# A change to a kernel

A Trainium2 kernel in Tile for eight cores. Each change is traced through the code before it is run; then its result is given, and at the end why.

## The inputs

From the reference program:

~~~python
kernel_name = 'mk_xattn_ffn_d1_seqx_r4_5dd2bf'
~~~

The reference program's inputs, by name, type and shape, before any split over the cores:

~~~text
x: bfloat16 [4, 1024, 256]
ctx_1024: bfloat16 [4, 154, 256]
L0_xattn_Wq: bfloat16 [256, 256]
L0_xattn_bq: bfloat16 [256]
L0_xattn_Wk: bfloat16 [256, 256]
L0_xattn_bk: bfloat16 [256]
L0_xattn_Wv: bfloat16 [256, 256]
L0_xattn_bv: bfloat16 [256]
L0_xattn_Wo: bfloat16 [256, 256]
L0_xattn_bo: bfloat16 [256]
L0_ffn_router_w: bfloat16 [256, 8]
L0_ffn_router_b: bfloat16 [8]
L0_ffn_expert_up: bfloat16 [8, 1024, 256]
L0_ffn_expert_down: bfloat16 [8, 256, 1024]
~~~

## The kernel

This version passes the check below.

~~~python
from concourse import bass, mybir
from concourse.replica_groups import CoreAddress, get_dma_mask_from_physical, logical_to_physical_core_id
BF = mybir.dt.bfloat16
F32 = mybir.dt.float32
F16 = mybir.dt.float16
I32 = mybir.dt.int32
U32 = mybir.dt.uint32
ACTF = mybir.ActivationFunctionType
ALU = mybir.AluOpType
AX = mybir.AxisListType
ENG = mybir.EngineType
GROUP = [list(range(8))]
T, D, H, S, E = 512, 256, 16, 154, 8
HT = 256
NS = 512
EPS = 1e-5
CORES = ("core_a", "core_b", "hbm")
def input_shard_spec():
    return {
        "x": (("core_a", "core_b"), "hbm", None),
        "ctx_1024": (("core_a", "core_b"), None, None),
        "L0_ffn_expert_up": (None, CORES, None),
        "L0_ffn_expert_down": (None, None, CORES),
    }
def kernel(tc, ins, outs):
    nc = tc.nc
    out = outs[0]
    V, A, P, G = nc.vector, nc.scalar, nc.tensor, nc.gpsimd
    with tc.sbuf_pool(name="sb", bufs=1) as sb, tc.psum_pool(name="ps", bufs=1) as ps:
        def b1(shape, dt, name):
            return ps.tile(shape, dt, tag="b1", bufs=4, name=name)
        def b2(shape, dt, name):
            return ps.tile(shape, dt, tag="b2", bufs=2, name=name)
        wall = sb.tile([128, 4, 8, 2, 512], BF, name="wall")
        obig = sb.tile([128, 8, 4, D], BF, name="obig")
        with tc.collective(replica_groups=GROUP, shared_outs=[wall[:], obig[:]], sems=7) as cc:
            with tc.manual_schedule(engines={ENG.PE, ENG.Activation, ENG.DVE, ENG.Pool, ENG.SP}):
                body(tc, nc, ins, out, V, A, P, G, sb, b1, b2, wall, obig, cc)
def body(tc, nc, ins, out, V, A, P, G, sb, b1, b2, wall, obig, cc):
    x = sb.tile([128, 4, D], BF, name="x")
    w4 = sb.tile([128, 4, 2, D], BF, name="w4")
    ctx = sb.tile([77, 2, D], BF, name="ctx")
    up = sb.tile([128, 8, D], BF, name="up")
    dn = sb.tile([128, 8, 2, 128], BF, name="dn")
    rows = sb.tile([128, 4, D], BF, name="rows")
    rw = sb.tile([128, 2, E], BF, name="rw")
    rb = sb.tile([128, E], BF, name="rb")
    ident = sb.tile([128, 128], BF, name="ident")
    ones = sb.tile([128, 128], BF, name="ones")
    avg = sb.tile([128, 128], BF, name="avg")
    m8 = sb.tile([128, 8], BF, name="m8")
    m2 = sb.tile([128, 4], BF, name="m2")
    tri = sb.tile([128, 128], BF, name="tri")
    warm = sb.tile([128, 512], BF, name="warm")
    iota = sb.tile([128, NS], F16, name="iota")
    e8 = sb.tile([128, E], F32, name="e8")
    cmin = sb.tile([1, 2, E], F32, name="cmin")
    epst = sb.tile([128, 1], F32, name="epst")
    shift = sb.tile([128, 1], F32, name="shift")
    nhalf = sb.tile([128, 2], F32, name="nhalf")
    econst = sb.tile([128, 1], F32, name="econst")
    cT = sb.tile([128, 2, S], BF, name="cT")
    ct4 = sb.tile([128, 2, 4, 32], BF, name="ct4")
    kT = sb.tile([128, 2, 160], BF, name="kT")
    va = sb.tile([128, H, 17], BF, name="va")
    vt = sb.tile([128, 4, 4, 17], BF, name="vt")
    yes = [sb.tile([128, 2, HT], BF, name="ye%d" % i) for i in range(2)]
    xgs = [sb.tile([128, 2, 768], BF, name="xg%d" % h) for h in range(2)]
    xv = ins["x"][0].rearrange("(n p) d -> p n d", p=128)
    upv = ins["L0_ffn_expert_up"].rearrange("e p d -> p e d")
    dnv = ins["L0_ffn_expert_down"].rearrange("e (p t) f -> p e t f", t=2)
    def load_w(eng, i, nm):
        eng.dma_start(out=w4[:, i], in_=ins["L0_xattn_" + nm].rearrange("(t p) d -> p t d", p=128))
    V.memset(rb[:], 0.0)
    nc.sync.dma_start(out=x[:, 0:2], in_=xv[:, 0:2])
    nc.scalar.dma_start(out=ctx[:], in_=ins["ctx_1024"][0].rearrange("(p t) d -> p t d", t=2))
    load_w(nc.scalar, 0, "Wk")
    load_w(nc.sync, 2, "Wq")
    nc.sync.dma_start(out=up[:, 0:4], in_=upv[:, 0:4])
    nc.sync.dma_start(out=dn[:, 0:4], in_=dnv[:, 0:4])
    load_w(nc.sync, 1, "Wv")
    nc.sync.dma_start(out=x[:, 2:4], in_=xv[:, 2:4])
    nc.sync.dma_start(out=up[:, 4:8], in_=upv[:, 4:8])
    nc.sync.dma_start(out=dn[:, 4:8], in_=dnv[:, 4:8])
    load_w(nc.sync, 3, "Wo")
    nc.sync.dma_start(out=rw[:], in_=ins["L0_ffn_router_w"].rearrange("(t p) e -> p t e", p=128))
    nc.sync.dma_start(out=rb[0:1], in_=ins["L0_ffn_router_b"].rearrange("(o d) -> o d", o=1))
    A.preload_act_table_set("natural_log_exp_and_others")
    V.memset(rows[:], 0.0)
    V.memset(ones[:], 1.0)
    V.memset(avg[:], 1.0 / 128)
    V.memset(warm[:], 0.0)
    V.memset(ident[:], 1.0)
    V.memset(m8[:], 1.0)
    V.memset(m2[:], 1.0)
    V.memset(tri[:], 1.0)
    V.memset(epst[:], EPS)
    V.memset(shift[:], -30.0)
    V.memset(nhalf[:], -0.5)
    V.memset(econst[:], 2.718281828459045)
    V.memset(cmin[:, 0], 1.0)
    V.memset(cmin[:, 1], 0.0)
    V.memset(kT[:], 0.0)
    V.memset(ct4[:], 0.0)
    V.memset(va[:, :, 16:17], 1.0)
    for i, nm in ((1, "bk"), (0, "bq"), (2, "bv"), (3, "bo")):
        G.dma_start(out=rows[0:1, i], in_=ins["L0_xattn_" + nm].rearrange("(o d) -> o d", o=1))
        if i == 0:
            G.affine_select(out=ident[:], in_=ident[:], compare_op=ALU.is_equal, fill=0.0, base=0,
                            pattern=[[-1, 128]], channel_multiplier=1)
    G.affine_select(out=m8[:], in_=m8[:], compare_op=ALU.is_ge, fill=0.0, base=0,
                    pattern=[[-16, 8]], channel_multiplier=1)
    G.affine_select(out=m8[:], in_=m8[:], compare_op=ALU.is_ge, fill=0.0, base=15,
                    pattern=[[16, 8]], channel_multiplier=-1)
    G.affine_select(out=m2[:], in_=m2[:], compare_op=ALU.is_ge, fill=0.0, base=0,
                    pattern=[[-32, 4]], channel_multiplier=1)
    G.affine_select(out=m2[:], in_=m2[:], compare_op=ALU.is_ge, fill=0.0, base=25,
                    pattern=[[32, 4]], channel_multiplier=-1)
    G.affine_select(out=tri[:], in_=tri[:], compare_op=ALU.is_gt, fill=0.0, base=0,
                    pattern=[[1, 128]], channel_multiplier=-1)
    G.iota(iota[:], pattern=[[1, NS]], base=0, channel_multiplier=0, allow_small_or_imprecise_dtypes=True)
    G.iota(e8[:], pattern=[[1, E]], base=0, channel_multiplier=0, allow_small_or_imprecise_dtypes=True)
    G.tensor_copy(out=vt[:, :, :, 16], in_=m2[:, None, :].to_broadcast([128, 4, 4]))
    def pads():
        for tl in xgs:
            G.memset(tl[:, :, NS:768], 0.0)
        for tl in yes:
            G.memset(tl[:], 0.0)
    wT = sb.tile([128, 4, 2, D], BF, name="wT")
    bcol = sb.tile([128, 4], F32, name="bcol")
    bob = sb.tile([128, 2, 128], BF, name="bob")
    km = sb.tile([128, 2, 8, 128], BF, name="km")
    kt = sb.tile([128, 2, 8, 32], BF, name="kt")
    xT = sb.tile([128, 4, 2, 128], BF, name="xT")
    qT = sb.tile([128, 2, T], BF, name="qT")
    x1 = sb.tile([128, 4, D], F32, name="x1")
    xb = sb.tile([128, 4, D], BF, name="xb")
    lg = sb.tile([128, 4, E], F32, name="lg")
    ob = sb.tile([128, 4, D], BF, name="ob")
    wmine = sb.tile([128, 4, 2, 512], BF, name="wmine")
    hs = [{"ks": (2 * h, 2 * h + 1), "h": h} for h in range(2)]
    def tl(h, shape, dt, nm):
        t_ = sb.tile(shape, dt, name="%s%d" % (nm, h))
        hs[h][nm] = t_
        return t_
    def weight_T(i, copy, ps=b1):
        pt = ps([128, 2, D], BF, "pt")
        for di in range(2):
            for do in range(2):
                P.transpose(pt[:, di, do * 128:(do + 1) * 128], w4[:, i, do, di * 128:(di + 1) * 128], ident[:])
        copy(out=wT[:, i], in_=pt[:])
    def bias_cols(i, dst, copy=V.tensor_copy, wide=None):
        pb = b1([128, 2], F32, "pb")
        for t in range(2):
            P.matmul(pb[:, t:t + 1], lhsT=rows[:, i, t * 128:(t + 1) * 128], rhs=ones[:, 0:1], start=True, stop=True)
        copy(out=dst, in_=pb[:, :, None].to_broadcast([128, 2, wide]) if wide else pb[:])
    def ln_stats(h, src, nm):
        st, mv = tl(h, [128, 2, 6], F32, nm + "st"), tl(h, [128, 2, 2], F32, nm)
        for i, k in enumerate(hs[h]["ks"]):
            V.bn_stats(out=st[:, i], in_=src[:, k])
        for i in range(2):
            V.bn_aggr(out=mv[:, i], in_=st[:, i])
    def rstd1(h):
        rs = tl(h, [128, 2], F32, "rs1")
        if h == 0:
            A.activation(out=rs[:], in_=hs[h]["l1"][:, :, 1], func=ACTF.Ln, bias=epst[:])
            A.activation(out=rs[:], in_=rs[:], func=ACTF.Exp, scale=-0.5)
        else:
            G.tensor_scalar(out=rs[:], in0=hs[h]["l1"][:, :, 1], scalar1=EPS, scalar2=None, op0=ALU.add)
            G.tensor_tensor(out=rs[:], in0=rs[:], in1=nhalf[:], op=ALU.pow)
    def normal(h, eng, src, dst, mv, rs):
        for i, k in enumerate(hs[h]["ks"]):
            eng.tensor_scalar(out=dst[:, k], in0=src[:, k], scalar1=mv[:, i, 0:1], scalar2=rs[:, i:i + 1],
                              op0=ALU.subtract, op1=ALU.mult)
    xn = sb.tile([128, 4, D], BF, name="xn")
    def xn_T(h, copy):
        xnT = tl(h, [128, 2, HT], BF, "xnT")
        pt = b1([128, 2, HT], BF, "pt")
        for i, k in enumerate(hs[h]["ks"]):
            for d in range(2):
                P.transpose(pt[:, d, i * 128:(i + 1) * 128], xn[:, k, d * 128:(d + 1) * 128], ident[:])
        copy(out=xnT[:], in_=pt[:])
    def q_mm(h):
        pq = hs[h]["pq"] = b1([128, 2, HT], F32, "pq")
        for t in range(2):
            for d in range(2):
                P.matmul(pq[:, t], lhsT=wT[:, 2, d, t * 128:(t + 1) * 128], rhs=hs[h]["xnT"][:, d],
                         start=d == 0, stop=d == 1)
    def q_out(h, t, act):
        qs = slice(h * HT, (h + 1) * HT)
        pq = hs[h]["pq"][:, t]
        if act:
            A.activation(out=qT[:, t, qs], in_=pq, func=ACTF.Identity, bias=bcol[:, t:t + 1])
        else:
            V.tensor_scalar(out=qT[:, t, qs], in0=pq, scalar1=bcol[:, t:t + 1], scalar2=None, op0=ALU.add)
    def mask_keys(eng, t, g):
        hsl = slice(4 * g, 4 * g + 4)
        eng.tensor_tensor(out=km[:, t, hsl], in0=kT[:, t, None, 0:128].to_broadcast([128, 4, 128]),
                          in1=m8[:, hsl, None].to_broadcast([128, 4, 128]), op=ALU.mult)
    def mask_tail(eng, t):
        eng.tensor_tensor(out=kt[:, t], in0=kT[:, t, None, 128:160].to_broadcast([128, 8, 32]),
                          in1=m8[:, :, None].to_broadcast([128, 8, 32]), op=ALU.mult)
    def chunk_T(c, copy, ps=b1):
        pt = ps([128, 2, 512], BF, "pt")
        for j in range(2):
            e = 2 * c + j
            for b in range(2):
                P.transpose(pt[:, j, b * 128:(b + 1) * 128], up[:, e, b * 128:(b + 1) * 128], ident[:])
                P.transpose(pt[:, j, 256 + b * 128:384 + b * 128], dn[:, e, b], ident[:])
        hs[0]["chunk"] = pt
        if copy:
            chunk_out(c, copy)
    def chunk_out(c, copy):
        for j in range(2) if c == 0 else (slice(0, 2),):
            copy(out=wmine[:, c, j], in_=hs[0]["chunk"][:, j])
    def chunk_send(c):
        inc = cc.remote_dma_broadcast_einops(
            wall[:, c].rearrange("p r e f -> p r (e f)"), wmine[:, c].rearrange("p e f -> p (e f)"),
            remote_sem=cc.sems[c], repeat="R p f -> S p R f")
        cc.wait_inc(cc.sems[c], inc, acquire=[wall[:, c]])
    def raw_T(h, copy):
        pt = b1([128, 2, 2, 128], BF, "pt")
        for i in range(2):
            for d in range(2):
                P.transpose(pt[:, i, d], x[:, 2 * h + i, d * 128:(d + 1) * 128], ident[:])
        copy(out=xT[:, 2 * h:2 * h + 2], in_=pt[:])
    def values():
        pv = b1([128, 2, D], F32, "pv")
        for i in range(2):
            for d in range(2):
                P.matmul(pv[:, i], lhsT=cT[:, d, 0:128] if i == 0 else ct4[:, d].rearrange("p a b -> p (a b)"),
                         rhs=wT[:, 1, d], start=d == 0, stop=False)
            P.matmul(pv[:, i], lhsT=ones[:], rhs=rows[:, 2], start=False, stop=True)
        V.tensor_copy(out=va[:, :, 0:16], in_=pv[:, 0].rearrange("p (h d) -> p h d", h=H))
        V.tensor_tensor(out=vt[:, :, :, 0:16], in0=pv[:, 1].rearrange("p (g h d) -> p g h d", g=4, h=4),
                        in1=m2[:, None, :, None].to_broadcast([128, 4, 4, 16]), op=ALU.mult)
    def score_pre(h):
        hs[h]["psc"] = b2([128, 4, HT], F32, "psc")
        return hs[h]["psc"][:, 0:2].rearrange("p a b -> p (a b)")
    def score(h, u, now=True):
        psc = hs[h].pop("psc", None) or b2([128, 4, HT], F32, "psc")
        for j in range(4):
            if u < 4:
                t = u // 2
                lhsT = km[:, t, (4 * u + j) % 8]
            else:
                t = j // 2
                lhsT = kt[:, t, 4 * (j % 2):4 * (j % 2) + 4].rearrange("p a b -> p (a b)")
            P.matmul(psc[:, j], lhsT=lhsT, rhs=qT[:, t, h * HT:(h + 1) * HT], start=True, stop=True)
        hs[h]["psc", u] = psc
        if now:
            score_exp(h, u)
    def score_exp(h, u):
        psc = hs[h]["psc", u]
        pe = sb.tile([128, 4, HT], BF, tag="pe", bufs=5, name="pe")
        A.activation(out=pe[:], in_=psc[:], func=ACTF.Exp, bias=shift[:], scale=0.25)
        hs[h]["pe", u] = pe
    def attend(h, u, pavs=None, lhs=None, tiles=(0, 1)):
        if "pav" not in hs[h]:
            hs[h]["pav"] = [b1([128, H, 17], F32, "pav%d" % k) for k in range(2)]
        for k in range(2):
            for j in range(4):
                if u < 4:
                    o, rhs = hs[h]["pav"][k][:, 4 * u + j, :], va[:, 4 * u + j, :]
                else:
                    o, rhs = hs[h]["pav"][k][:, 4 * j:4 * j + 4, :], vt[:, j]
                P.matmul(o, lhsT=hs[h]["pe", u][:, j, k * 128:(k + 1) * 128], rhs=rhs, start=u == 0 and j == 0,
                         stop=(u == 4 and j == 3), skip_group_check=True)
    def norm_sums(h, k):
        if k == 0:
            tl(h, [128, 2, H], F32, "rl")
        V.reciprocal(out=hs[h]["rl"][:, k], in_=hs[h]["pav"][k][:, :, 16])
    def sum_check(h):
        rc, ok = tl(h, [128, 2, H], F32, "rc"), tl(h, [128, 2, H], BF, "ok")
        V.tensor_scalar(out=rc[:], in0=hs[h]["rl"][:], scalar1=1e-20, scalar2=1e30, op0=ALU.max, op1=ALU.min)
        V.tensor_tensor(out=ok[:], in0=rc[:], in1=hs[h]["rl"][:], op=ALU.is_equal)
    def sum_flag(h):
        pf = b1([128, 2 * H], F32, "pf")
        P.matmul(pf[:], lhsT=ones[:], rhs=hs[h]["ok"][:].rearrange("p k h -> p (k h)"), start=True, stop=True)
        fl = tl(h, [1, 1], I32, "fl")
        with nc.allow_low_precision(reason="a count of at most 4096 is exact"):
            V.tensor_reduce(out=fl[:], in_=pf[0:1], axis=AX.X, op=ALU.add)
    def unless_safe(h, gelu):
        good = nc.values_load(hs[h]["fl"][:], engines=[ENG.PE, ENG.Activation, ENG.DVE], min_val=0,
                              max_val=256 * H, skip_runtime_bounds_check_because="a count of at most 4096 rows")
        with tc.If(good < 256 * H, preferred_fallthrough_block=False):
            if gelu:
                A.preload_act_table_set("natural_log_exp_and_others")
            for i in range(2):
                attend_max(h, i)
                post_pre(h, i)
                post_mm(h, i)
            for i in range(2):
                post_stats(h, i)
            post_aggr(h)
            A.activation(out=hs[h]["rs2"][:], in_=hs[h]["l2"][:, :, 1], func=ACTF.Ln, bias=epst[:])
            A.activation(out=hs[h]["rs2"][:], in_=hs[h]["rs2"][:], func=ACTF.Exp, scale=-0.5)
            post_copy(h, V.tensor_copy)
            if gelu:
                A.preload_act_table_set("gelu_and_others")
    def attend_max(h, i):
        tok = slice((2 * h + i) * 128, (2 * h + i + 1) * 128)
        for c in range(2):
            for g in range(2):
                pm = b1([128, 4, 128], F32, "pm")
                P.matmul(pm[:], lhsT=qT[:, c, tok], rhs=km[:, c, 4 * g:4 * g + 4], start=True, stop=True)
                A.copy(out=sm[:, 4 * g:4 * g + 4, 0:128], in_=pm[:])
            pm = b1([128, 8, 32], F32, "pm")
            P.matmul(pm[:], lhsT=qT[:, c, tok], rhs=kt[:, c], start=True, stop=True)
            A.copy(out=sm[:, :, 128:S], in_=pm[:, :, 0:26])
            V.tensor_reduce(out=mx[:], in_=sm[:], axis=AX.X, op=ALU.max)
            V.tensor_tensor(out=sm[:], in0=sm[:], in1=mx[:, :, None].to_broadcast([128, 8, S]), op=ALU.subtract)
            V.memset(et[:], 0.0)
            A.activation(out=em[:], in_=sm[:, :, 0:128], func=ACTF.Exp, scale=0.25)
            A.activation(out=et[:, :, 0:26], in_=sm[:, :, 128:S], func=ACTF.Exp, scale=0.25)
            pT = b1([128, 8, 128], BF, "pm")
            for j in range(8):
                P.transpose(pT[:, j], em[:, j], ident[:])
            V.tensor_copy(out=eT[:, 0:8], in_=pT[:])
            pT = b1([128, 2, 128], BF, "pm")
            for j in range(2):
                P.transpose(pT[:, j], et[:, 4 * j:4 * j + 4].rearrange("p a b -> p (a b)"), ident[:])
            V.tensor_copy(out=eT[:, 8:10], in_=pT[:])
            pa = b1([128, 8, 17], F32, "pm")
            for j in range(8):
                P.matmul(pa[:, j], lhsT=eT[:, j], rhs=va[:, 8 * c + j], start=j == 0, stop=False, skip_group_check=True)
            for j in range(2):
                P.matmul(pa[:, 4 * j:4 * j + 4], lhsT=eT[:, 8 + j], rhs=vt[:, 2 * c + j], start=False, stop=j == 1,
                         skip_group_check=True)
            V.reciprocal(out=mx[:], in_=pa[:, :, 16])
            V.tensor_tensor(out=hs[h]["ao"][:, i, 8 * c:8 * c + 8], in0=pa[:, :, 0:16],
                            in1=mx[:, :, None].to_broadcast([128, 8, 16]), op=ALU.mult)
        av = hs[h]["ao"][:, i].rearrange("p h d -> p (h d)")
        pT = b1([128, 2, 128], BF, "pm")
        for d in range(2):
            P.transpose(pT[:, d], av[:, d * 128:(d + 1) * 128], ident[:])
        V.tensor_copy(out=hs[h]["aT"][:, i], in_=pT[:])
    sm = sb.tile([128, 8, S], F32, name="sm")
    mx = sb.tile([128, 8], F32, name="mx")
    em = sb.tile([128, 8, 128], BF, name="em")
    et = sb.tile([128, 8, 32], BF, name="et")
    eT = sb.tile([128, 10, 128], BF, name="eT")
    def attn_out(h, k):
        if k == 0:
            tl(h, [128, 2, H, 16], BF, "ao")
        V.tensor_tensor(out=hs[h]["ao"][:, k], in0=hs[h]["pav"][k][:, :, 0:16],
                        in1=hs[h]["rl"][:, k, :, None].to_broadcast([128, H, 16]), op=ALU.mult)
    def attn_T(h, i, copy, ps=b1):
        pt = ps([128, 2, 128], BF, "pt")
        if i == 0:
            tl(h, [128, 2, 2, 128], BF, "aT")
        av = hs[h]["ao"][:, i].rearrange("p h d -> p (h d)")
        for d in range(2):
            P.transpose(pt[:, d], av[:, d * 128:(d + 1) * 128], ident[:])
        copy(out=hs[h]["aT"][:, i], in_=pt[:])
    rw2 = sb.tile([128, 2, 2, E], BF, name="rw2")
    mw2 = sb.tile([128, 3, 2, E], BF, name="mw2")
    rbb = sb.tile([128, E], F32, name="rbb")
    def split(dst, src, shape, nm):
        hi32 = sb.tile(shape, F32, name=nm)
        G.tensor_copy(out=dst[0], in_=src)
        G.tensor_copy(out=hi32[:], in_=dst[0])
        G.tensor_tensor(out=dst[1], in0=src, in1=hi32[:], op=ALU.subtract)
    def router_weights1():
        pr = b1([128, 2, E], F32, "pr")
        for d in range(2):
            P.matmul(pr[:, 0], lhsT=ones[:], rhs=rw[:, d], start=d == 0, stop=d == 1)
        P.matmul(pr[:, 1], lhsT=ones[:], rhs=rb[:], start=True, stop=True)
        rwc = sb.tile([128, 2, E], F32, name="rwc")
        for d in range(2):
            V.scalar_tensor_tensor(out=rwc[:, d], in0=pr[:, 0], scalar=-1.0 / D, in1=rw[:, d],
                                   op0=ALU.mult, op1=ALU.add)
        V.tensor_copy(out=rbb[:], in_=pr[:, 1])
        split((rw2[:, :, 0], rw2[:, :, 1]), rwc[:], [128, 2, E], "rwh")
    def router_weights2():
        pr = b1([128, 3, E], F32, "pr")
        for i in range(2):
            for o in range(2):
                for w in range(2):
                    P.matmul(pr[:, i], lhsT=w4[:, 3, o, i * 128:(i + 1) * 128], rhs=rw2[:, o, w],
                             start=o + w == 0, stop=o + w == 2)
        for o in range(2):
            for w in range(2):
                P.matmul(pr[:, 2], lhsT=bob[:, o], rhs=rw2[:, o, w], start=o + w == 0, stop=o + w == 2)
        mw = sb.tile([128, 3, E], F32, name="mw")
        A.copy(out=mw[:], in_=pr[:])
        split((mw2[:, :, 0], mw2[:, :, 1]), mw[:], [128, 3, E], "mwh")
    def post_pre(h, i):
        if ("po", i) not in hs[h]:
            if h:
                po = b1([128, 2, D], F32, "po")
                hs[h]["po", 0], hs[h]["po", 1] = po[:, 0], po[:, 1]
            else:
                hs[h]["po", i] = b1([128, D], F32, "po")[:]
        po = hs[h]["po", i]
        P.matmul(po, lhsT=ones[:], rhs=rows[:, 3], start=True, stop=False)
        P.matmul(po, lhsT=ident[:], rhs=x[:, 2 * h + i], start=False, stop=False)
    def post_mm(h, i):
        po = hs[h]["po", i]
        for d in range(2):
            P.matmul(po, lhsT=hs[h]["aT"][:, i, d], rhs=wT[:, 3, d], start=False, stop=d == 1)
    def post_stats(h, i):
        if "l2" not in hs[h]:
            tl(h, [128, 2, 6], F32, "l2st")
            tl(h, [128, 2, 2], F32, "l2")
        V.bn_stats(out=hs[h]["l2st"][:, i], in_=hs[h]["po", i])
    def post_aggr(h):
        for i in range(2):
            V.bn_aggr(out=hs[h]["l2"][:, i], in_=hs[h]["l2st"][:, i])
    def post_copy(h, copy):
        for i in range(2):
            copy(out=x1[:, 2 * h + i], in_=hs[h]["po", i])
    def post_logits(h):
        if "pl" not in hs[h]:
            hs[h]["pl"] = b1([128, 2, E], F32, "pl")
        pl = hs[h]["pl"]
        for i, k in enumerate(hs[h]["ks"]):
            ops = [(avg[:], mw2[:, 2, w]) for w in range(2)]
            ops += [(xT[:, k, d], rw2[:, d, w]) for d in range(2) for w in range(2)]
            ops += [(hs[h]["aT"][:, i, d], mw2[:, d, w]) for d in range(2) for w in range(2)]
            for n, (l, r) in enumerate(ops):
                P.matmul(pl[:, i], lhsT=l, rhs=r, start=n == 0, stop=n == len(ops) - 1)
    def rstd2(h):
        mv, ve, rs = hs[h]["l2"], tl(h, [128, 2], F32, "ve"), tl(h, [128, 2], F32, "rs2")
        V.tensor_scalar(out=ve[:], in0=mv[:, :, 1], scalar1=EPS, scalar2=None, op0=ALU.add)
        G.tensor_tensor(out=rs[:], in0=ve[:], in1=nhalf[:], op=ALU.pow)
    def normal2(h):
        if h == 0:
            normal(h, G, x1, xb, hs[h]["l2"], hs[h]["rs2"])
            return
        mv, rs, nb = hs[h]["l2"], hs[h]["rs2"], tl(h, [128, 2], F32, "nb")
        V.scalar_tensor_tensor(out=nb[:], in0=mv[:, :, 0], scalar=-1.0, in1=rs[:], op0=ALU.mult, op1=ALU.mult)
        for i, k in enumerate(hs[h]["ks"]):
            A.activation(out=xb[:, k], in_=x1[:, k], func=ACTF.Identity, bias=nb[:, i:i + 1], scale=rs[:, i:i + 1])
    def route(h):
        for i, k in enumerate(hs[h]["ks"]):
            V.scalar_tensor_tensor(out=lg[:, k], in0=hs[h]["pl"][:, i], scalar=hs[h]["rs2"][:, i:i + 1], in1=rbb[:],
                                   op0=ALU.mult, op1=ALU.add)
        srt, idx = tl(h, [128, 2, 8], F32, "srt"), tl(h, [128, 2, 8], U32, "idx")
        for i, k in enumerate(hs[h]["ks"]):
            V.max(out=srt[:, i], in_=lg[:, k])
        for i, k in enumerate(hs[h]["ks"]):
            V.max_index(out=idx[:, i], in_max=srt[:, i], in_values=lg[:, k])
        idf = tl(h, [128, 2, 2], F32, "idf")
        V.tensor_copy(out=idf[:], in_=idx[:, :, 0:2])
        cm = tl(h, [128, 2, 2, 2, E], F32, "cm")
        for w, op in enumerate((ALU.is_equal, ALU.is_gt)):
            V.tensor_tensor(out=cm[:, w], in0=e8[:, None, None, :].to_broadcast([128, 2, 2, E]),
                            in1=idf[:, :, :, None].to_broadcast([128, 2, 2, E]), op=op)
        mk = tl(h, [128, 2, 2, E], BF, "mk")
        V.tensor_tensor(out=mk[:].rearrange("p k w e -> p w k e"), in0=cm[:, :, :, 0], in1=cm[:, :, :, 1], op=ALU.add)
    def route_mm(h):
        mk = hs[h]["mk"]
        pp = hs[h]["pp"] = b1([128, 4, E], F32, "pp")
        P.matmul(pp[:, 2:4], lhsT=ones[:], rhs=mk[:, 0], start=True, stop=False)
        P.matmul(pp[:, 2:4], lhsT=ones[:], rhs=mk[:, 1], start=False, stop=True)
        for k in range(2):
            P.matmul(pp[:, k], lhsT=tri[:], rhs=mk[:, k, 0], start=True, stop=False)
            if k:
                P.matmul(pp[:, k], lhsT=ones[:], rhs=mk[:, 0, 0], start=False, stop=False)
            for k2 in range(2):
                P.matmul(pp[:, k], lhsT=ones[:], rhs=mk[:, k2, 1], start=False, stop=k2 == 1)
    def slots(h):
        pp, cm = hs[h]["pp"], hs[h]["cm"]
        cnt = tl(h, [1, 2, E], I32, "cnt")
        V.tensor_tensor(out=cnt[:], in0=pp[0:1, 2:4], in1=cmin[:], op=ALU.max)
        sp, sl = tl(h, [128, 2, 2, E], F32, "sp"), tl(h, [128, 2, 2], F32, "sl")
        V.tensor_tensor(out=sp[:], in0=cm[:, 0], in1=pp[:, 0:2, None, :].to_broadcast([128, 2, 2, E]), op=ALU.mult)
        V.tensor_reduce(out=sl[:], in_=sp[:], axis=AX.X, op=ALU.add)
    def one_hots(h, b):
        oh = tl(h, [128, 2, 2, 256], BF, "oh%d" % b)
        for k in range(2):
            for j in range(2):
                V.tensor_scalar(out=oh[:, k, j], in0=iota[:, b * 256:(b + 1) * 256],
                                scalar1=hs[h]["sl"][:, k, j:j + 1], scalar2=None, op0=ALU.is_equal)
    def fill(tile_, n):
        for _ in range(n):
            P.matmul(tile_, lhsT=warm[:, 0:128], rhs=warm[:], start=True, stop=True)
    def gather_pre(h, b, nfill=0):
        pg = hs[h]["pg", b] = b1([128, 2, 256], F32, "pg")
        fill(pg[:].rearrange("p a b -> p (a b)"), nfill)
    def one_sum(h, b):
        hs[h]["os%d" % b], oh = x[:, 2 * b:2 * b + 2], hs[h]["oh%d" % b]
        V.tensor_tensor(out=hs[h]["os%d" % b], in0=oh[:, :, 0], in1=oh[:, :, 1], op=ALU.add)
    def gather(h, b, copy):
        pg = hs[h]["pg", b]
        if "os%d" % b in hs[h]:
            sel = [(i, hs[h]["os%d" % b][:, i]) for i in range(2)]
        else:
            sel = [(i, hs[h]["oh%d" % b][:, i, j]) for i in range(2) for j in range(2)]
        for d in range(2):
            for n, (i, o) in enumerate(sel):
                P.matmul(pg[:, d], lhsT=xb[:, 2 * h + i, d * 128:(d + 1) * 128], rhs=o, start=n == 0,
                         stop=n == len(sel) - 1)
        copy(out=xgs[h][:, :, b * 256:(b + 1) * 256], in_=pg[:])
    def choice_exp(h):
        ex, srt = tl(h, [128, 2, 8], F32, "ex"), hs[h]["srt"]
        G.tensor_tensor(out=ex[:], in0=srt[:], in1=srt[:, :, 0:1].to_broadcast([128, 2, 8]), op=ALU.subtract)
        if h == 0:
            A.activation(out=ex[:], in_=ex[:], func=ACTF.Exp)
            return
        G.tensor_tensor(out=ex[:], in0=econst[:, None, :].to_broadcast([128, 2, 8]), in1=ex[:], op=ALU.pow)
    def choice_weights(h):
        ex, w1 = hs[h]["ex"], tl(h, [128, 2], F32, "w1")
        V.tensor_reduce(out=w1[:], in_=ex[:], axis=AX.X, op=ALU.add)
        V.reciprocal(out=w1[:], in_=w1[:])
        tl(h, [128, 4, HT], BF, "ow")
    def slot_sums(h, b):
        oh = hs[h]["oh%d" % b]
        for k in range(2):
            V.scalar_tensor_tensor(out=oh[:, k, 0], in0=oh[:, k, 1], scalar=hs[h]["ex"][:, k, 1:2], in1=oh[:, k, 0],
                                   op0=ALU.mult, op1=ALU.add)
    def slot_weights(h, b, copy):
        pw = b1([128, 2, HT], BF, "pw")
        for n in range(2):
            for k in range(2):
                P.transpose(pw[:, n, k * 128:(k + 1) * 128], hs[h]["oh%d" % b][:, k, 0, n * 128:(n + 1) * 128], ident[:])
        copy(out=hs[h]["ow"][:, 2 * b:2 * b + 2], in_=pw[:])
    why = "counts and offsets of at most 512 one-hot slots"
    def load4(h, w, engine, q):
        _, v = nc.values_load_multi_w_load_instructions(
            hs[h]["cnt"][:, w, 4 * q:4 * q + 4], engines=[engine], min_val=1 - w, max_val=HT * (1 + w),
            skip_runtime_bounds_check_because=why)
        return list(v)
    def shapes(h, eng, kind, key, pattern, qs=(0, 1)):
        regs = [eng.shape_register(8 * h + e) for e in range(E)]
        for q in qs:
            n = load4(h, 0, kind, q)
            eng.move_shape(regs[4 * q:4 * q + 4], [[(1, i)] + pattern for i in n])
        hs[h][key] = regs
    def sizes_pe(h):
        shapes(h, P, ENG.PE, "rp", [])
    def sizes_act(h):
        shapes(h, A, ENG.Activation, "ra", [(HT, 4)])
    def offsets_dve(h, q):
        if q == 0:
            tl(h, [128, 2, 768], BF, "yT")
            hs[h]["offv"] = []
        hs[h]["offv"] += load4(h, 1, ENG.DVE, q)
    def sizes_dve(h, q):
        shapes(h, V, ENG.DVE, "rv%d" % q, [(HT, 2)], (q,))
    def sizes_pool(h):
        hs[h]["offg"] = load4(h, 1, ENG.Pool, 0) + load4(h, 1, ENG.Pool, 1)
    def fetch(h, e, eng=G):
        if e == 0:
            hs[h]["xe", 0] = xgs[h][:, :, 0:HT]
            return
        xe = sb.tile([128, 2, HT], BF, tag="xe", bufs=4, name="xe")
        off = hs[h]["offv" if eng is V else "offg"][e]
        eng.tensor_copy(out=xe[:], in_=xgs[h][:, :, bass.ds(off, HT)])
        hs[h]["xe", e] = xe
    def up_(h, e):
        hh = sb.tile([128, 8, HT], BF, tag="hh", bufs=2, name="hh")
        hs[h]["hh", e] = hh
        rp, ra, xe = hs[h]["rp"][e], hs[h]["ra"][e], hs[h]["xe", e]
        for g in range(2):
            ph = b2([128, 4, HT], F32, "ph")
            for r in range(4):
                for d in range(2):
                    P.matmul(ph[:, r].shape_from_register(rp),
                             lhsT=wall[:, e // 2, 4 * g + r, e % 2, d * 128:(d + 1) * 128],
                             rhs=xe[:, d].shape_from_register(rp), start=d == 0, stop=d == 1)
            A.activation(out=hh[:, 4 * g:4 * g + 4].shape_from_register(ra), in_=ph[:].shape_from_register(ra),
                         func=ACTF.Gelu)
    def down_mm(h, e):
        rp, hh = hs[h]["rp"][e], hs[h]["hh", e]
        py = hs[h]["py", e] = b1([128, 2, HT], F32, "py")
        for t in range(2):
            for r in range(8):
                P.matmul(py[:, t].shape_from_register(rp),
                         lhsT=wall[:, e // 2, r, e % 2, 256 + t * 128:384 + t * 128],
                         rhs=hh[:, r].shape_from_register(rp), start=r == 0, stop=r == 7)
    def down_out(h, e):
        rv, ye, py = hs[h]["rv%d" % (e // 4)][e], yes[e % 2], hs[h]["py", e]
        V.tensor_copy(out=ye[:].shape_from_register(rv), in_=py[:].shape_from_register(rv))
        V.tensor_copy(out=hs[h]["yT"][:, :, bass.ds(hs[h]["offv"][e], HT)], in_=ye[:])
    def down_last(h, e):
        rp, hh = hs[h]["rp"][e], hs[h]["hh", e]
        for t in range(2):
            py = b1([128, HT], F32, "py%d" % t)
            P.matmul(py[:], lhsT=warm[:, 0:128], rhs=warm[:, 0:HT], start=True, stop=False, skip_group_check=True)
            for r in range(8):
                P.matmul(py[:].shape_from_register(rp),
                         lhsT=wall[:, e // 2, r, e % 2, 256 + t * 128:384 + t * 128],
                         rhs=hh[:, r].shape_from_register(rp), start=False, stop=r == 7, skip_group_check=True)
            V.tensor_copy(out=hs[h]["yT"][:, t, bass.ds(hs[h]["offv"][e], HT)], in_=py[:])
    def combine_T(h):
        ys = tl(h, [128, 4, D], BF, "ys")
        yv = ys[:].rearrange("p b (q t) -> p b t q", t=2)
        for g in range(2):
            pt = b1([128, 2, 2, 128], BF, "pt")
            for b in range(2):
                for d in range(2):
                    P.transpose(pt[:, b, d], hs[h]["yT"][:, d, (2 * g + b) * 128:(2 * g + b + 1) * 128], ident[:])
            (V.tensor_copy, A.copy)[g](out=yv[:, 2 * g:2 * g + 2], in_=pt[:])
    def combine_mm(h):
        ys = hs[h]["ys"]
        for i in range(2):
            k = 2 * h + i
            pz = b1([128, D], F32, "pz")
            for b in range(4):
                P.matmul(pz[:], lhsT=hs[h]["ow"][:, b, i * 128:(i + 1) * 128], rhs=ys[:, b], start=b == 0, stop=b == 3)
            V.scalar_tensor_tensor(out=ob[:, k], in0=pz[:], scalar=hs[h]["w1"][:, i:i + 1], in1=x1[:, k],
                                   op0=ALU.mult, op1=ALU.add)
    ov = out.rearrange("b (g k p) d -> p (b g) k d", g=2, p=128)
    def send(ks, sem):
        inc = cc.remote_dma_broadcast_einops(
            obig[:, :, ks].rearrange("p r k d -> p r (k d)"), ob[:, ks].rearrange("p k d -> p (k d)"),
            remote_sem=sem, repeat="R p f -> S p R f")
        cc.wait_inc(sem, inc, acquire=[obig[:, :, ks]])
        for k in range(ks.start, ks.stop):
            nc.sync.dma_start(out=ov[:, :, k], in_=obig[:, :, k])
    def send_root(pieces):
        def phys(arm, r):
            return logical_to_physical_core_id(arm.logical - arm.logical % 8 + r, arm.node_id_4)
        for arm in tc.SwitchCoreId([ENG.Pool, ENG.SP], n=256):
            rank, root = arm.logical % 8, phys(arm, 0)
            if rank:
                to = CoreAddress.from_physical(root)
                for k, sem in pieces:
                    cc.remote_dma(obig[:, rank, k], ob[:, k], remote_sem=sem, pid=to.pnc, routing_id=to.rid,
                                  dma_engine_mask=get_dma_mask_from_physical(phys(arm, rank), root))
            else:
                inc = sum(get_dma_mask_from_physical(phys(arm, r), root).bit_count() for r in range(1, 8))
                for k, sem in pieces:
                    nc.sync.dma_start(out=ov[:, 0, k], in_=ob[:, k])
                for k, sem in pieces:
                    cc.wait_inc(sem, inc, acquire=[obig[:, 1:8, k]])
                    nc.sync.dma_start(out=ov[:, 1:8, k], in_=obig[:, 1:8, k])
    wu = b1([128, 512], F32, "wu")
    fill(wu[:], 5)
    ln_stats(0, x, "l1")
    rstd1(0)
    pt = b1([128, 2, 2, 80], BF, "pt")
    for d in range(2):
        for t in range(2):
            P.transpose(pt[:, d, t, 0:77], ctx[:, t, d * 128:(d + 1) * 128], ident[0:77, 0:77])
    V.tensor_copy(out=cT[:].rearrange("p d (t k) -> p d t k", t=2), in_=pt[:, :, :, 0:77])
    G.tensor_copy(out=ct4[:, :, :, 0:26], in_=cT[:, :, None, 128:154].to_broadcast([128, 2, 4, 26]))
    raw_T(0, A.copy)
    weight_T(0, A.copy)
    normal(0, V, x, xn, hs[0]["l1"], hs[0]["rs1"])
    weight_T(2, V.tensor_copy)
    xn_T(0, V.tensor_copy)
    bias_cols(1, bcol[:, 2:4])
    pks = []
    for t in range(2):
        pk = b1([128, S], F32, "pk")
        pks.append(pk)
        for d in range(2):
            P.matmul(pk[:], lhsT=wT[:, 0, d, t * 128:(t + 1) * 128], rhs=cT[:, d], start=d == 0, stop=d == 1)
    V.tensor_scalar(out=kT[:, 0, 0:S], in0=pks[0][:], scalar1=bcol[:, 2:3], scalar2=None, op0=ALU.add)
    A.activation(out=kT[:, 1, 0:S], in_=pks[1][:], func=ACTF.Identity, bias=bcol[:, 3:4])
    bias_cols(0, bcol[:, 0:2])
    q_mm(0)
    mask_keys(V, 0, 0)
    q_out(0, 0, True)
    mask_keys(G, 1, 0)
    mask_keys(V, 0, 1)
    sc = score_pre(0)
    chunk_T(0, None)
    mask_keys(G, 1, 1)
    score(0, 0)
    q_out(0, 1, False)
    weight_T(1, V.tensor_copy)
    score(0, 1)
    chunk_out(0, V.tensor_copy)
    mask_tail(G, 1)
    mask_tail(G, 0)
    chunk_send(0)
    ln_stats(1, x, "l1")
    score(0, 2)
    values()
    rstd1(1)
    score(0, 3)
    router_weights1()
    score(0, 4)
    bias_cols(3, bob[:], A.copy, 128)
    chunk_T(1, V.tensor_copy)
    chunk_send(1)
    pads()
    normal(1, V, x, xn, hs[1]["l1"], hs[1]["rs1"])
    attend(0, 0)
    attend(0, 1)
    attend(0, 2)
    attend(0, 3)
    weight_T(3, A.copy, b2)
    attend(0, 4)
    xn_T(1, A.copy)
    for k in range(2):
        norm_sums(0, k)
        attn_out(0, k)
    chunk_T(2, A.copy, b2)
    chunk_send(2)
    attn_T(0, 0, V.tensor_copy, b2)
    post_pre(0, 0)
    q_mm(1)
    attn_T(0, 1, V.tensor_copy, b2)
    q_out(1, 0, True)
    q_out(1, 1, True)
    sum_check(0)
    router_weights2()
    post_mm(0, 0)
    post_stats(0, 0)
    post_pre(0, 1)
    post_mm(0, 1)
    sum_flag(0)
    post_stats(0, 1)
    post_copy(0, A.copy)
    score(1, 0, False)
    score(1, 1, False)
    post_aggr(0)
    rstd2(0)
    unless_safe(0, False)
    post_logits(0)
    score_exp(1, 0)
    normal2(0)
    score_exp(1, 1)
    attend(1, 0)
    score(1, 2)
    route(0)
    attend(1, 1)
    score(1, 3)
    route_mm(0)
    slots(0)
    one_hots(0, 0)
    score(1, 4)
    attend(1, 2)
    choice_exp(0)
    A.preload_act_table_set("gelu_and_others")
    attend(1, 3)
    sizes_act(0)
    sizes_pool(0)
    one_hots(0, 1)
    chunk_T(3, V.tensor_copy, b2)
    chunk_send(3)
    gather_pre(0, 0)
    gather(0, 0, V.tensor_copy)
    sizes_pe(0)
    gather_pre(0, 1)
    gather(0, 1, A.copy)
    offsets_dve(0, 0)
    fetch(0, 0)
    fetch(0, 1, V)
    attend(1, 4)
    for e in range(2, 5):
        fetch(0, e)
    for k in range(2):
        norm_sums(1, k)
        attn_out(1, k)
    sum_check(1)
    sizes_dve(0, 0)
    order = [(0, e) for e in range(8)] + [(1, e) for e in range(8)]
    def after(n):
        if n == 0:
            raw_T(1, A.copy)
        if n == 1:
            sum_flag(1)
            attn_T(1, 0, V.tensor_copy)
            attn_T(1, 1, V.tensor_copy)
            fetch(0, 5)
        if n == 2:
            for i in range(2):
                post_pre(1, i)
                post_mm(1, i)
            for i in range(2):
                post_stats(1, i)
            post_aggr(1)
            rstd2(1)
            post_copy(1, A.copy)
            fetch(0, 6)
            offsets_dve(0, 1)
            sizes_dve(0, 1)
        if n == 3:
            post_logits(1)
            fetch(0, 7)
            route(1)
        if n == 4:
            normal2(1)
            route_mm(1)
            slots(1)
            one_hots(1, 0)
            one_hots(1, 1)
            one_sum(1, 0)
            one_sum(1, 1)
        if n == 5:
            sizes_act(1)
            for q in range(2):
                offsets_dve(1, q)
                sizes_dve(1, q)
            choice_exp(1)
        if n == 6:
            sizes_pe(1)
            sizes_pool(1)
            gather_pre(1, 0)
            gather(1, 0, A.copy)
            gather_pre(1, 1)
            gather(1, 1, V.tensor_copy)
        if n == 7:
            for e in range(4):
                fetch(1, e)
            choice_weights(0)
            slot_sums(0, 0)
            slot_sums(0, 1)
        if n == 8:
            slot_weights(0, 0, V.tensor_copy)
            slot_weights(0, 1, A.copy)
            fetch(1, 4)
        if n == 9:
            combine_T(0)
            fetch(1, 5)
            choice_weights(1)
            slot_sums(1, 0)
            slot_sums(1, 1)
        if n == 10:
            combine_mm(0)
            send(slice(0, 2), cc.sems[4])
            fetch(1, 6)
        if n == 11:
            slot_weights(1, 0, V.tensor_copy)
            fetch(1, 7)
        if n == 12:
            slot_weights(1, 1, V.tensor_copy)
    for n in range(len(order) + 1):
        if n < len(order):
            up_(*order[n])
        if n == 3:
            unless_safe(1, True)
        if n:
            if n == len(order):
                down_last(*order[n - 1])
            else:
                down_mm(*order[n - 1])
                down_out(*order[n - 1])
        after(n)
    fill(b1([128, 512], F32, "wu")[:], 3)
    combine_T(1)
    combine_mm(1)
    send_root(((2, cc.sems[5]), (3, cc.sems[6])))
~~~

## The check

Each version is built for the chip and then run in the instruction-level simulator with its race detector on. The run must end, and the outputs must be finite and agree with the reference within bounds. A version can fail by a data race, a semaphore race, a deadlock, NaN or inf, wrong values, a read of memory that it has not written, or a refusal by the build. The simulator fills memory that was never written with NaN and refuses most reads of bytes that still belong to an earlier tile. Tile gives a tile its slot at its first write; tiles of one tag take their slots in the order in which the code first writes them, while other ready work may be reordered; a deadlock over slots is found when the kernel is built. The race detector takes semaphore waits and drains, with what follows from them, as order. Queue order serves between TensorE's matmuls and transposes, except in the row-tile case below; on another engine it does not order a compute instruction's write after an earlier compute instruction's read, whatever the distance. It also counts as data races, when nothing orders them, two engines on one PSUM bank and 32-partition quadrant, reads included; two matmuls from different row tiles of one tiling mode into one bank and quadrant; and two Pool instructions in which different Q7 cores both read or both write the same 16 partitions, the cores being counted from each operand's start partition. A wait on an engine's compute instruction covers its earlier compute instructions. Most reads of SBUF or PSUM bytes last written under another tensor's name are refused, padding included.

## Change 1, to the kernel above

~~~diff
--- before.py
+++ after.py
@@ -284,44 +284,45 @@
         good = nc.values_load(hs[h]["fl"][:], engines=[ENG.PE, ENG.Activation, ENG.DVE], min_val=0,
                               max_val=256 * H, skip_runtime_bounds_check_because="a count of at most 4096 rows")
         with tc.If(good < 256 * H, preferred_fallthrough_block=False):
+            pms = b1([128, 512], F32, "pm"), b1([128, 8, 128], BF, "pmT")
             if gelu:
                 A.preload_act_table_set("natural_log_exp_and_others")
-            for i in range(2):
-                attend_max(h, i)
-                post_pre(h, i)
-                post_mm(h, i)
-            for i in range(2):
-                post_stats(h, i)
-            post_aggr(h)
-            A.activation(out=hs[h]["rs2"][:], in_=hs[h]["l2"][:, :, 1], func=ACTF.Ln, bias=epst[:])
-            A.activation(out=hs[h]["rs2"][:], in_=hs[h]["rs2"][:], func=ACTF.Exp, scale=-0.5)
-            post_copy(h, V.tensor_copy)
-            if gelu:
+                for i in range(2):
+                    attend_max(h, i, *pms)
                 A.preload_act_table_set("gelu_and_others")
-    def attend_max(h, i):
+            else:
+                for i in range(2):
+                    attend_max(h, i, *pms)
+                    post_pre(h, i)
+                    post_mm(h, i)
+                for i in range(2):
+                    post_stats(h, i)
+                post_aggr(h)
+                A.activation(out=hs[h]["rs2"][:], in_=hs[h]["l2"][:, :, 1], func=ACTF.Ln, bias=epst[:])
+                A.activation(out=hs[h]["rs2"][:], in_=hs[h]["rs2"][:], func=ACTF.Exp, scale=-0.5)
+                post_copy(h, V.tensor_copy)
+    def attend_max(h, i, pmf, pT):
         tok = slice((2 * h + i) * 128, (2 * h + i + 1) * 128)
         for c in range(2):
             for g in range(2):
-                pm = b1([128, 4, 128], F32, "pm")
-                P.matmul(pm[:], lhsT=qT[:, c, tok], rhs=km[:, c, 4 * g:4 * g + 4], start=True, stop=True)
-                A.copy(out=sm[:, 4 * g:4 * g + 4, 0:128], in_=pm[:])
-            pm = b1([128, 8, 32], F32, "pm")
-            P.matmul(pm[:], lhsT=qT[:, c, tok], rhs=kt[:, c], start=True, stop=True)
+                pm = pmf[:].rearrange("p (a b) -> p a b", a=4)
+                P.matmul(pm, lhsT=qT[:, c, tok], rhs=km[:, c, 4 * g:4 * g + 4], start=True, stop=True)
+                A.copy(out=sm[:, 4 * g:4 * g + 4, 0:128], in_=pm)
+            pm = pmf[:, 0:256].rearrange("p (a b) -> p a b", a=8)
+            P.matmul(pm, lhsT=qT[:, c, tok], rhs=kt[:, c], start=True, stop=True)
             A.copy(out=sm[:, :, 128:S], in_=pm[:, :, 0:26])
             V.tensor_reduce(out=mx[:], in_=sm[:], axis=AX.X, op=ALU.max)
             V.tensor_tensor(out=sm[:], in0=sm[:], in1=mx[:, :, None].to_broadcast([128, 8, S]), op=ALU.subtract)
             V.memset(et[:], 0.0)
             A.activation(out=em[:], in_=sm[:, :, 0:128], func=ACTF.Exp, scale=0.25)
             A.activation(out=et[:, :, 0:26], in_=sm[:, :, 128:S], func=ACTF.Exp, scale=0.25)
-            pT = b1([128, 8, 128], BF, "pm")
             for j in range(8):
                 P.transpose(pT[:, j], em[:, j], ident[:])
             V.tensor_copy(out=eT[:, 0:8], in_=pT[:])
-            pT = b1([128, 2, 128], BF, "pm")
             for j in range(2):
                 P.transpose(pT[:, j], et[:, 4 * j:4 * j + 4].rearrange("p a b -> p (a b)"), ident[:])
-            V.tensor_copy(out=eT[:, 8:10], in_=pT[:])
-            pa = b1([128, 8, 17], F32, "pm")
+            V.tensor_copy(out=eT[:, 8:10], in_=pT[:, 0:2])
+            pa = pmf[:, 0:136].rearrange("p (a b) -> p a b", a=8)
             for j in range(8):
                 P.matmul(pa[:, j], lhsT=eT[:, j], rhs=va[:, 8 * c + j], start=j == 0, stop=False, skip_group_check=True)
             for j in range(2):
@@ -331,10 +332,9 @@
             V.tensor_tensor(out=hs[h]["ao"][:, i, 8 * c:8 * c + 8], in0=pa[:, :, 0:16],
                             in1=mx[:, :, None].to_broadcast([128, 8, 16]), op=ALU.mult)
         av = hs[h]["ao"][:, i].rearrange("p h d -> p (h d)")
-        pT = b1([128, 2, 128], BF, "pm")
         for d in range(2):
             P.transpose(pT[:, d], av[:, d * 128:(d + 1) * 128], ident[:])
-        V.tensor_copy(out=hs[h]["aT"][:, i], in_=pT[:])
+        V.tensor_copy(out=hs[h]["aT"][:, i], in_=pT[:, 0:2])
     sm = sb.tile([128, 8, S], F32, name="sm")
     mx = sb.tile([128, 8], F32, name="mx")
     em = sb.tile([128, 8, 128], BF, name="em")
@@ -425,13 +425,7 @@
         V.tensor_scalar(out=ve[:], in0=mv[:, :, 1], scalar1=EPS, scalar2=None, op0=ALU.add)
         G.tensor_tensor(out=rs[:], in0=ve[:], in1=nhalf[:], op=ALU.pow)
     def normal2(h):
-        if h == 0:
-            normal(h, G, x1, xb, hs[h]["l2"], hs[h]["rs2"])
-            return
-        mv, rs, nb = hs[h]["l2"], hs[h]["rs2"], tl(h, [128, 2], F32, "nb")
-        V.scalar_tensor_tensor(out=nb[:], in0=mv[:, :, 0], scalar=-1.0, in1=rs[:], op0=ALU.mult, op1=ALU.mult)
-        for i, k in enumerate(hs[h]["ks"]):
-            A.activation(out=xb[:, k], in_=x1[:, k], func=ACTF.Identity, bias=nb[:, i:i + 1], scale=rs[:, i:i + 1])
+        normal(h, G, x1, xb, hs[h]["l2"], hs[h]["rs2"])
     def route(h):
         for i, k in enumerate(hs[h]["ks"]):
             V.scalar_tensor_tensor(out=lg[:, k], in0=hs[h]["pl"][:, i], scalar=hs[h]["rs2"][:, i:i + 1], in1=rbb[:],
@@ -728,36 +722,33 @@
     attend(1, 2)
     choice_exp(0)
     A.preload_act_table_set("gelu_and_others")
-    attend(1, 3)
     sizes_act(0)
     sizes_pool(0)
     one_hots(0, 1)
-    chunk_T(3, V.tensor_copy, b2)
-    chunk_send(3)
     gather_pre(0, 0)
     gather(0, 0, V.tensor_copy)
+    attend(1, 3)
     sizes_pe(0)
     gather_pre(0, 1)
     gather(0, 1, A.copy)
     offsets_dve(0, 0)
+    sizes_dve(0, 0)
     fetch(0, 0)
     fetch(0, 1, V)
-    attend(1, 4)
-    for e in range(2, 5):
-        fetch(0, e)
-    for k in range(2):
-        norm_sums(1, k)
-        attn_out(1, k)
-    sum_check(1)
-    sizes_dve(0, 0)
     order = [(0, e) for e in range(8)] + [(1, e) for e in range(8)]
     def after(n):
         if n == 0:
+            for e in range(2, 5):
+                fetch(0, e)
+            chunk_T(3, V.tensor_copy)
+            chunk_send(3)
+            attend(1, 4)
+            for k in range(2):
+                norm_sums(1, k)
+                attn_out(1, k)
+            sum_check(1)
             raw_T(1, A.copy)
         if n == 1:
-            sum_flag(1)
-            attn_T(1, 0, V.tensor_copy)
-            attn_T(1, 1, V.tensor_copy)
             fetch(0, 5)
         if n == 2:
             for i in range(2):
@@ -771,12 +762,12 @@
             fetch(0, 6)
             offsets_dve(0, 1)
             sizes_dve(0, 1)
+            post_logits(1)
         if n == 3:
-            post_logits(1)
             fetch(0, 7)
+            normal2(1)
             route(1)
         if n == 4:
-            normal2(1)
             route_mm(1)
             slots(1)
             one_hots(1, 0)
@@ -803,10 +794,10 @@
             slot_sums(0, 0)
             slot_sums(0, 1)
         if n == 8:
+            fetch(1, 4)
+        if n == 9:
             slot_weights(0, 0, V.tensor_copy)
             slot_weights(0, 1, A.copy)
-            fetch(1, 4)
-        if n == 9:
             combine_T(0)
             fetch(1, 5)
             choice_weights(1)
@@ -824,16 +815,20 @@
     for n in range(len(order) + 1):
         if n < len(order):
             up_(*order[n])
-        if n == 3:
-            unless_safe(1, True)
+        if n == 2:
+            sum_flag(1)
+            attn_T(1, 0, V.tensor_copy)
+            attn_T(1, 1, V.tensor_copy)
         if n:
             if n == len(order):
                 down_last(*order[n - 1])
             else:
                 down_mm(*order[n - 1])
+                if n == 2:
+                    unless_safe(1, True)
                 down_out(*order[n - 1])
         after(n)
-    fill(b1([128, 512], F32, "wu")[:], 3)
+    fill(b1([128, 512], F32, "wu")[:], 2)
     combine_T(1)
     combine_mm(1)
     send_root(((2, cc.sems[5]), (3, cc.sems[6])))
~~~

### Trace

1. The hunks in order.
- `unless_safe` / `attend_max`: two `b1` tiles, `pm` (512 F32) and `pmT` (8x128 BF), now serve every iteration. For h=1 the `post_*` calls leave the `If`.
- `normal2`: h=1 goes from ScalarE to GpSimd, and `nb` goes.
- Prologue: `attend(1, 3)` moves after `gather(0, 0)`. `sizes_dve(0, 0)` moves up. `chunk_T(3)`, `attend(1, 4)`, the `fetch` calls 2 to 4, `norm_sums`/`attn_out` and `sum_check(1)` go into `after(0)`, and `chunk_T(3)` uses tag `b1`.
- `sum_flag(1)` and `attn_T(1, *)` move to n=2 before `down_mm`. `unless_safe(1, True)` moves to n=2 between `down_mm` and `down_out`.
- `post_logits(1)` goes to `after(2)`, `normal2(1)` to `after(3)`, `slot_weights(0, *)` to `after(9)`.
- The final fill drops from 3 matmuls to 2.

2. Shapes of the shared tiles. `pmf` is 512 x 4 = 2048 bytes, one bank. Its views are 4x128, 8x32 (256 columns) and 8x17 (136 columns), all dividing evenly. `pT` is 8 x 128 x 2 = 2048 bytes, one bank. The copies to `eT[:, 8:10]` and `aT[:, i]` read `pT[:, 0:2]`, which the two transposes just before them wrote. No column is read before a write.

3. Does reuse of one bank break the accumulation? For c=0 the order is `pm` g=0, ACT copy, `pm` g=1, copy, tail matmul, copy, then `pa`. `pa` j=0 has `start=True`; the Trainium skill's PSUM page says such a matmul clears the bits of the whole bank, so j=1 to 7 overwrite and the `vt` matmuls accumulate. All of them are one group, and earlier contents were copied out. Each overwrite of `pmf` or `pT` touches a tile with recorded ACT or DVE readers, so the dependency tracking orders it, also from c=0 to c=1 and i=0 to i=1. Closed.

4. Do the held tiles exhaust `b1` (4 slots) for h=0? Live at the `If`: `po` 0 and `po` 1, both read again by `post_stats` and `post_copy` inside. `pf` has its last read in `sum_flag(0)`, already issued. `pq` was drained by `q_out(1, *)`, and router `pr` by `A.copy`. Adding `pm` and `pmT` gives exactly 4. `post_pre(0, i)` finds the key `("po", i)` and allocates nothing. `pl` comes after the block, when all four can go. The count just fits.

5. The same for h=1 at n=2. Sequence: `pf`, `pt`, `pt`, `py` of (0,1), then `pm`, `pmT`. `pf` is released by the DVE reduce and the `pt` tiles by DVE copies, all queued before the block. `py` is held until `down_out` behind the `If`. Three slots are live, and none inside the block needs `py` freed. No cycle.

6. With the `post_*` calls gone from the h=1 block, is stale data used? `attend_max` rewrites `ao` and `aT` of h=1. `post_pre`, `post_mm`, `post_stats`, `post_aggr`, `rstd2` and `post_copy` run in `after(2)`, after the block, and `post_logits(1)` follows there. All read the corrected `aT`. `ao` and `aT` have slots from `attn_out` in `after(0)` and `attn_T` at n=2. The table goes to exp and back to gelu inside the block, while `up_(0, 2)` is earlier on the ACT queue and `up_(0, 3)` later. `rstd2(1)` uses Pool `pow`, so no Ln is needed.

7. `normal2(1)` on GpSimd: operands `x1` (SBUF F32), `l2` and `rs2` pointer scalars, output `xb` BF. No PSUM operand, and all start at partition 0, so each Q7 core keeps its own partitions. `rs2` is written in `after(2)` on Pool and `l2` by DVE; these are tracked reads. `gather(1, 0)` in `after(6)` reads `xb` afterwards.

8. Prologue slots. `pav0` and `pav1` of h=1 stay live until `attn_out(1, k)` in `after(0)`. Counted as if held together, `pl` and `pp` of h=0 bring the count to 4, then `pg` 0 and `pg` 1 again to 4. In `after(0)` chunk `pt` (2x512 BF = 2048 bytes, one bank) and raw `pt` make 4 with the `pav` pair. `down_mm(0, 0)` at n=1 needs one released: the chunk copy and `attn_out` on DVE and the raw copy on ACT are queued ahead and wait on nothing later. `attend` keeps start only at u=0, and its banks belong to it alone, so interleaved `up_` matmuls do not clear its bits. All five `pe` tiles fit `bufs=5`.

9. Tag `xe`, 4 slots: expert 1 from DVE, 2 to 4 from Pool in `after(0)`. `fetch(0, 5)` in `after(1)` takes the slot of expert 1, whose reader `up_(0, 1)` is issued at n=1. `fetch(0, 6)` follows `up_(0, 2)`. `up_(0, 0)` reads `xgs` directly, and its `rp`, `ra` exist. `hh`: `up_(0, 2)` reuses the slot of (0,0), read by `down_mm(0, 0)` at n=1. No waiting circle appears.

10. Can `chunk_send(3)` behind `up_(0, 0)` hang across cores? `up_(0, 0)` needs chunk 0 from all cores, sent in the prologue without dependence on chunk 3. `wall[:, 3]` is first read by `up_(0, 6)` at n=6. Sems 0 to 3 keep one use each. No core holds back what another needs first.

11. Remaining places. `down_out(0, 1)` uses `rv0` and `offv` 0 to 3, loaded before the loop. `post_logits(1)` in `after(2)` needs `xT[:, 2:4]` from `raw_T(1)` in `after(0)`; `po` and `pl` are two slots, then `py` at n=3. `one_sum` overwrites `x` in `after(4)`, after `post_pre(1)` in `after(2)`. `slot_weights(0)` in `after(9)` reads `oh` after `slot_sums` in `after(7)` and precedes `combine_mm(0)`. The fill result is never read.

12. No step produced a fault. The riskiest new access is the h=0 `If`, with `pm` and `pmT` held beside the two `po` tiles. It is closed by the `b1` count of exactly 4 and by `post_pre` reusing `hs[h]["po", i]`. The forecast is a pass, with the tight slot count as the residual doubt.

Verdict before the run: it passes the check (chance of passing: 83 in 100).

### Result

The version passed the check.

## Why change 1 passed

A near version deadlocked:

~~~text
concourse.bass_interp.DeadlockException: Deadlock detected!
Tile pm_1142 (needed by I-1140, BassTileConditionalBlock from kernel.py::286) is waiting for a slot of tag 'b1' of pool 'ps' (bufs=4); only 1 of that tag's slots is held (by py_1118), but this control-flow block can't start until as many are free as its body uses.
If the tiles on a line above must be live at the same time, raise bufs= for their tag or give some of them another tag.
Core 0, ins I-1315, InstTensorCopy from kernel.py::571 deadlocked waiting for instruction I-1140, BassTileConditionalBlock from kernel.py::286 to start in instruction I-1315
[cut]
~~~

From that version to this one:

~~~diff
--- before.py
+++ after.py
@@ -285,12 +285,13 @@
                               max_val=256 * H, skip_runtime_bounds_check_because="a count of at most 4096 rows")
         with tc.If(good < 256 * H, preferred_fallthrough_block=False):
+            pms = b1([128, 512], F32, "pm"), b1([128, 8, 128], BF, "pmT")
             if gelu:
                 A.preload_act_table_set("natural_log_exp_and_others")
                 for i in range(2):
-                    attend_max(h, i)
+                    attend_max(h, i, *pms)
                 A.preload_act_table_set("gelu_and_others")
             else:
                 for i in range(2):
-                    attend_max(h, i)
+                    attend_max(h, i, *pms)
                     post_pre(h, i)
                     post_mm(h, i)
@@ -301,13 +302,13 @@
                 A.activation(out=hs[h]["rs2"][:], in_=hs[h]["rs2"][:], func=ACTF.Exp, scale=-0.5)
                 post_copy(h, V.tensor_copy)
-    def attend_max(h, i):
+    def attend_max(h, i, pmf, pT):
         tok = slice((2 * h + i) * 128, (2 * h + i + 1) * 128)
         for c in range(2):
             for g in range(2):
-                pm = b1([128, 4, 128], F32, "pm")
-                P.matmul(pm[:], lhsT=qT[:, c, tok], rhs=km[:, c, 4 * g:4 * g + 4], start=True, stop=True)
-                A.copy(out=sm[:, 4 * g:4 * g + 4, 0:128], in_=pm[:])
-            pm = b1([128, 8, 32], F32, "pm")
-            P.matmul(pm[:], lhsT=qT[:, c, tok], rhs=kt[:, c], start=True, stop=True)
+                pm = pmf[:].rearrange("p (a b) -> p a b", a=4)
+                P.matmul(pm, lhsT=qT[:, c, tok], rhs=km[:, c, 4 * g:4 * g + 4], start=True, stop=True)
+                A.copy(out=sm[:, 4 * g:4 * g + 4, 0:128], in_=pm)
+            pm = pmf[:, 0:256].rearrange("p (a b) -> p a b", a=8)
+            P.matmul(pm, lhsT=qT[:, c, tok], rhs=kt[:, c], start=True, stop=True)
             A.copy(out=sm[:, :, 128:S], in_=pm[:, :, 0:26])
             V.tensor_reduce(out=mx[:], in_=sm[:], axis=AX.X, op=ALU.max)
@@ -316,13 +317,11 @@
             A.activation(out=em[:], in_=sm[:, :, 0:128], func=ACTF.Exp, scale=0.25)
             A.activation(out=et[:, :, 0:26], in_=sm[:, :, 128:S], func=ACTF.Exp, scale=0.25)
-            pT = b1([128, 8, 128], BF, "pm")
             for j in range(8):
                 P.transpose(pT[:, j], em[:, j], ident[:])
             V.tensor_copy(out=eT[:, 0:8], in_=pT[:])
-            pT = b1([128, 2, 128], BF, "pm")
             for j in range(2):
                 P.transpose(pT[:, j], et[:, 4 * j:4 * j + 4].rearrange("p a b -> p (a b)"), ident[:])
-            V.tensor_copy(out=eT[:, 8:10], in_=pT[:])
-            pa = b1([128, 8, 17], F32, "pm")
+            V.tensor_copy(out=eT[:, 8:10], in_=pT[:, 0:2])
+            pa = pmf[:, 0:136].rearrange("p (a b) -> p a b", a=8)
             for j in range(8):
                 P.matmul(pa[:, j], lhsT=eT[:, j], rhs=va[:, 8 * c + j], start=j == 0, stop=False, skip_group_check=True)
@@ -334,8 +333,7 @@
                             in1=mx[:, :, None].to_broadcast([128, 8, 16]), op=ALU.mult)
         av = hs[h]["ao"][:, i].rearrange("p h d -> p (h d)")
-        pT = b1([128, 2, 128], BF, "pm")
         for d in range(2):
             P.transpose(pT[:, d], av[:, d * 128:(d + 1) * 128], ident[:])
-        V.tensor_copy(out=hs[h]["aT"][:, i], in_=pT[:])
+        V.tensor_copy(out=hs[h]["aT"][:, i], in_=pT[:, 0:2])
     sm = sb.tile([128, 8, S], F32, name="sm")
     mx = sb.tile([128, 8], F32, name="mx")
~~~

The place where the near version broke is the demand on the four `b1` slots around the `If` block at n=2, where `unless_safe(1, True)` stands between `down_mm` and `down_out`. There `py` of expert (0,1) is held across the block, because its reader `down_out` is queued behind it. The near version's message states the rule: "this control-flow block can't start until as many are free as its body uses", with one slot held by `py_1118`.

In the near version `attend_max` called `b1` afresh for every `pm`, `pT` and `pa`, so its body cycled through 26 `b1` tiles (13 for each `i`). `py` left three slots free, and the message says that this was too few, so the body needed all four. The `InstTensorCopy` that the message names as waiting for the block, at line 571, is by a count of the printed lines the first copy in `down_out`, which reads `py`; that closes the circle.

The line that prevents it is `pms = b1([128, 512], F32, "pm"), b1([128, 8, 128], BF, "pmT")`: the h=1 body now uses two `b1` tiles, and 1 + 2 = 3 fits in 4. For h=0, `po` 0 and `po` 1 plus the two make exactly 4, and `post_pre` allocates nothing because `("po", i)` already exists. Reusing the two banks stays correct because each overwrite follows tracked ACT or DVE reads, and `pa` opens with `start=j == 0`, which clears the whole bank's bits.

The trace in hindsight. The forecast was right. Step 5 decided it: it counted `py` plus `pm` and `pmT` as three of four slots and noted that `py` waits for `down_out` behind the `If`; step 4 gave four for h=0. Both hold on recount. Neither step stated the message's rule that the whole block waits until as many slots are free as its body uses, but the counts satisfy it.

Step 8's "`pl` and `pp` of h=0 bring the count to 4, then `pg` 0 and `pg` 1 again to 4" overcounts in its first half: `pl` has its last read in `route(0)`, before `route_mm(0)` writes `pp`, so each makes 3 with the `pav` pair. Step 6 is loose in "All read the corrected `aT`": only `post_mm` and `post_logits` read it, `post_pre` does not, and the rest follow through `po`. Step 12 named the h=0 block as the riskiest place, while the near version broke at the h=1 block that step 5 counted. No step on which the forecast rests is shown false. The pass settles the doubt over the tight slot count at build time, and the simulator's verdict on the moved calls; the chip was not run.

To carry over: when a conditional block is moved between a PSUM tile's writer and its reader, add the slots held across the block by tiles that its body does not use to the slots that its body uses, and compare the sum with `bufs`, since Tile starts the block only when all of the body's slots that its tiles do not already hold are free.
